# A change to a kernel

A Trainium2 kernel in raw Bass. Each change is traced through the code before it is run; then its result is given, and at the end why.

## The kernel

This version passes the check below. Parts that the changes do not touch are left out, as marked.

~~~python
from contextlib import ExitStack
import concourse.bass as bass
from concourse import mybir
F32 = mybir.dt.float32
F32R = mybir.dt.float32r
BF16 = mybir.dt.bfloat16
ALU = mybir.AluOpType
ACT = mybir.ActivationFunctionType
AX_X = mybir.AxisListType.X
P = 128
HEADS = 16
HD = 64
SEQ = 64
EXPERTS = 16
# ... lines 15 to 19 left out
def at_least(eng, sem, value):
    if isinstance(value, int) and value <= 0:
        return
    eng.wait_ge(sem, value)
def xattn_moe_kernel(nc, x, ctx_in, mask, Wq, Wk, Wv, Wo, bo, gate_w, w_gate, w_up, w_down,
                     ws_gate, ws_up, ws_down, out):
    batches = x.shape[0]
    PAIRS = batches // 2
    BODIES = PAIRS // 4
    GROUPS = PAIRS // 2
    GT = 2 * P
    BLOCKS = EXPERTS // 2 + 1
    QUADS = PAIRS // 4
    LAG = 3
    QT = 4 * P
    x_tiles = x.rearrange("(t b) s d -> (t b s) d", b=2).rearrange("(t p) d -> p t d", p=P)
    out_tiles = out.rearrange("(t b) s d -> (t b s) d", b=2).rearrange("(t p) d -> p t d", p=P)
    with ExitStack() as stack:
        def sb(name, shape, dt=F32):
            return stack.enter_context(nc.sbuf_tensor(name, shape, dt))
        def sem(name):
            return stack.enter_context(nc.semaphore(name))
        bank = [stack.enter_context(nc.psum_tensor(f"bank{i}", [P, 512], F32)) for i in range(8)]
        rot = bank[0:3]
# ... lines 44 to 49 stand in the diff
        r_lo = sb("r_lo", [P, 2, HEADS, GT], F32R)
        pt_hi = sb("pt_hi", [P, 8, P], F32R)
        pt_lo = sb("pt_lo", [P, 8, P], F32R)
        probs = sb("probs", [P, HEADS, SEQ])
        craw = sb("craw", [P, 2, 4, P])
# ... lines 55 to 61 left out
        m_hi = sb("m_hi", [P, HEADS, P], F32R)
        m_lo = sb("m_lo", [P, HEADS, P], F32R)
        b_hi = sb("b_hi", [P, HEADS, P], F32R)
        b_lo = sb("b_lo", [P, HEADS, P], F32R)
# ... lines 66 to 69 left out
        maskb = sb("maskb", [P, PAIRS, SEQ], BF16)
        tri = sb("tri", [P, SEQ])
        ident = sb("ident", [P, P])
        ident_b = sb("ident_b", [P, P], BF16)
        mask_u8 = sb("mask_u8", [2, PAIRS, SEQ], mask.dtype)
        half_of = sb("half_of", [2, P], BF16)
        bo_col = sb("bo_col", [P, 1])
        gw_row = sb("gw_row", [EXPERTS, P])
        gw_t = sb("gw_t", [P, EXPERTS])
# ... lines 79 to 86 left out
        mean2 = sb("mean2", [P, PAIRS, 1])
        var_eps2 = sb("var_eps2", [P, PAIRS, 1])
        rstd2 = sb("rstd2", [P, PAIRS, 1])
        minus_half = sb("minus_half", [P, 1, 1])
        row_max = sb("row_max", [P, HEADS])
        row_sum = sb("row_sum", [P, HEADS])
        nan_probe = sb("nan_probe", [P, HEADS])
        inv_raw = sb("inv_raw", [P, HEADS])
        inv = sb("inv", [P, HEADS])
        score = sb("score", [P, 4, EXPERTS + 8])
        best = sb("best", [P, 4, 8])
        taken = sb("taken", [P, 4, 8])
        marked = sb("marked", [P, 4, EXPERTS + 8])
        best_sum = sb("best_sum", [P, 4, 1])
        best_inv = sb("best_inv", [P, 4, 1])
        picked = sb("picked", [P, 4, EXPERTS])
# ... lines 103 to 118 stand in the diff
        sg = keys_flat[:, 4096:5632].rearrange("p (n t) -> p n t", n=3)
        hid = keys_flat[:, 5632:8192].rearrange("p (n t) -> p n t", n=5)
        place = lambda n: n % 4 if n < BLOCKS - 1 else 4
        y_t = craw_flat[:, 0:QT]
        out_sb = craw_flat[:, QT:2 * QT].rearrange("p (n d) -> p n d", n=4)
        logit_fix, logit, logit_inv, logit_silu = [
            xn[:].rearrange("p k e -> p (k e)")[:, 64 * k:64 * k + 64].rearrange("p (t e) -> p t e", e=EXPERTS)
            for k in range(4)]
        wd_hi = m_hi[:, 0:BLOCKS, :]
        wd_lo = m_lo[:, 0:BLOCKS, :]
# ... lines 129 to 134 left out
        probs_flat = probs[:].rearrange("p h k -> p (h k)")
        x2_f = probs_flat[:, 0:QT]
        xn2 = probs_flat[:, QT:2 * QT].rearrange("p (n d) -> p n d", n=4)
        flat3 = lambda ap: ap.rearrange("p n d -> p (n d)")
        ffn_parts = [(flat3(wg_hi[:]), flat3(wg_lo[:]), wg_raw), (flat3(wu_hi[:]), flat3(wu_lo[:]), wu_raw),
# ... lines 140 to 145 stand in the diff
        sel_made, mask_neg_made = sem("sel_made"), sem("mask_neg_made")
        m_done, m_hi_made, m_lo_made = sem("m_done"), sem("m_hi_made"), sem("m_lo_made")
        wot_done, wot_copied = sem("wot_done"), sem("wot_copied")
        b_done, b_hi_made, b_lo_made = sem("b_done"), sem("b_hi_made"), sem("b_lo_made")
        mask_spread, mask_made = sem("mask_spread"), sem("mask_made")
        ctx_hi_made, ctx_lo_made = sem("ctx_hi_made"), sem("ctx_lo_made")
        ct_done, ct_hi_made, ct_lo_made = sem("ct_done"), sem("ct_hi_made"), sem("ct_lo_made")
        keys_done, keys_copied = sem("keys_done"), sem("keys_copied")
        ln_step, var_made, rstd_made = sem("ln_step"), sem("var_made"), sem("rstd_made")
        xn_made, xt_done, xt_copied = sem("xn_made"), sem("xt_done"), sem("xt_copied")
        scores_done, max_made, shifted, exp_made = sem("scores_done"), sem("max_made"), sem("shifted"), sem("exp_made")
        sum_made, inv_step, inv_made, probs_made = sem("sum_made"), sem("inv_step"), sem("inv_made"), sem("probs_made")
        pt_done, pt_hi_made, pt_lo_made = sem("pt_done"), sem("pt_hi_made"), sem("pt_lo_made")
        pv_done, r_hi_made, r_lo_made = sem("pv_done"), sem("r_hi_made"), sem("r_lo_made")
        attn_done, attn_copied, attn_turned, x2_made = sem("attn_done"), sem("attn_copied"), sem("attn_turned"), sem("x2_made")
        ffn_hi_made, ffn_lo_made = sem("ffn_hi_made"), sem("ffn_lo_made")
        gwt_done, gwt_copied = sem("gwt_done"), sem("gwt_copied")
        sel_f_made = sem("sel_f_made")
        ln2_step, var2_made, rstd2_made = sem("ln2_step"), sem("var2_made"), sem("rstd2_made")
        xn2_made, x2t_done = sem("xn2_made"), sem("x2t_done")
        x2_hi_made, x2_f_made, x2_lo_made = sem("x2_hi_made"), sem("x2_f_made"), sem("x2_lo_made")
        logit_done, logit_step, logit_made, silu_of_logit = sem("logit_done"), sem("logit_step"), sem("logit_made"), sem("silu_of_logit")
        top_step, route_made, route_turned, route_copied = sem("top_step"), sem("route_made"), sem("route_turned"), sem("route_copied")
        fill_made, route_step = sem("fill_made"), sem("route_step")
        gate_done, up_done, silu_made, hid_made = sem("gate_done"), sem("up_done"), sem("silu_made"), sem("hid_made")
        prod_made, hid_hi_made, hid_lo_made = sem("prod_made"), sem("hid_hi_made"), sem("hid_lo_made")
        y_done, y_copied, y_turned, out_made, out_stored = sem("y_done"), sem("y_copied"), sem("y_turned"), sem("out_made"), sem("out_stored")
        block = stack.enter_context(nc.Block())
        def once(bank_):
            return bank_[:].rearrange("p (b a k) -> p b a k", a=2, k=SEQ)[:, :, 0, :]
        @block.sync
        def _(sp):
            def load_ctx(group, parity):
                for half in range(2):
# ... lines 180 to 196 stand in the diff
                        continue
                    group = 2 * i + parity
                    sp.wait_ge(ctx_lo_made, group + 1)
                    sp.wait_ge(ct_done, group + 1)
                    load_ctx(group + 2, parity)
            with sp.Fori(0, BODIES - 1) as i:
                body(i, False)
            sp.wait_ge(scores_done, 2 * (PAIRS - 2))
            sp.dma_start(wg_raw[:, 0:1024].rearrange("p (e m) -> p e m", m=MID),
                         w_gate.rearrange("e h m -> h e m")).then_inc(ffn_in, 16)
            sp.dma_start(wg_raw[:, 1024:1088], ws_gate).then_inc(ffn_in, 16)
            sp.dma_start(wg_raw[:, 1088:1152], ws_up).then_inc(ffn_in, 16)
            sp.dma_start(wu_raw.rearrange("p (e m) -> p e m", m=MID),
                         w_up.rearrange("e h m -> h e m")).then_inc(ffn_in, 16)
            sp.dma_start(wd_raw[:, 0:1024].rearrange("p (n d) -> p n d", d=P),
                         w_down.rearrange("(n a) m d -> (a m) n d", a=2)).then_inc(ffn_in, 16)
            sp.dma_start(wd_raw[0:MID, 1024:1152], ws_down).then_inc(ffn_in, 16)
            with sp.Fori(0, QUADS) as quad:
                sp.wait_ge(out_made, quad + 1)
                sp.dma_start(out_tiles[:, bass.ds(4 * quad, 4), :], out_sb).then_inc(out_stored, 16)
            sp.wait_ge(out_stored, 16 * QUADS)
        @block.gpsimd
        def _(pool):
# ... lines 220 to 224 left out
            step(nc.gpsimd.memset(ident[:], 0.0))
            step(nc.gpsimd.affine_select(out=ident[:], in_=ident[:], compare_op=ALU.not_equal, fill=1.0,
                                         base=0, pattern=[[-1, P]], channel_multiplier=1))
            nc.gpsimd.tensor_copy(ident_b[:], ident[:]).then_inc(consts_made, 1)
            step(nc.gpsimd.memset(tri[:], 0.0))
            for half in range(2):
                rows = tri[half * SEQ:(half + 1) * SEQ, :]
                nc.gpsimd.affine_select(out=rows, in_=rows, compare_op=ALU.is_ge, fill=MASKED, base=0,
                                        pattern=[[-1, SEQ]], channel_multiplier=1).then_inc(consts_made, 1)
            step(nc.gpsimd.memset(half_of[:], 1.0))
            step(nc.gpsimd.affine_select(out=half_of[:], in_=half_of[:], compare_op=ALU.is_ge, fill=0.0,
                                         base=0, pattern=[[1, P]], channel_multiplier=-SEQ))
            nc.gpsimd.affine_select(out=half_of[:], in_=half_of[:], compare_op=ALU.is_ge, fill=0.0,
                                    base=SEQ - 1, pattern=[[-1, P]], channel_multiplier=SEQ).then_inc(consts_made, 1)
            def split_ctx(group, parity, round_):
                at_least(pool, pv_done, 8 * (group - 1))
# ... lines 241 to 247 left out
            def normalise(pair):
                pool.wait_ge(inv_made, pair + 1)
                for half in range(2):
                    heads = slice(8 * half, 8 * half + 8)
                    nc.gpsimd.tensor_tensor(probs[:, heads, :], probs[:, heads, :],
# ... lines 253 to 287 left out
            def spread_ones():
# ... lines 289 to 291 left out
                for first_row in (0, EXPERTS):
# ... lines 293 to 318 left out
            def quad_body(quad, first, last):
                for n in range(BLOCKS):
# ... lines 321 to 323 left out
                    if n == 4 and first:
# ... lines 325 to 332 left out
                quad_body(quad, False, False)
            quad_body(QUADS - 1, False, True)
        @block.tensor
        def _(pe):
            def three(out_, a_hi, a_lo, b_hi_, b_lo_, start=True, stop=True):
# ... lines 338 to 374 stand in the diff
                    last = nc.tensor.transpose(rot[1][:, b * P:(b + 1) * P], craw[:, parity, b, :], ident[:])
                last.then_inc(ct_done, 1)
            def turn_x(group, into):
                pe.wait_ge(xn_made, group + 1)
                for k in range(2):
                    last = nc.tensor.transpose(into[:, k * P:(k + 1) * P], xn[:, k, :], ident[:])
                last.then_inc(xt_done, 1)
            def project_keys(j, into):
                for a in range(2):
                    h = 2 * j + a
                    last = three(into[:, a * GT:(a + 1) * GT], m_hi[:, h, :], m_lo[:, h, :], ct_hi[:], ct_lo[:])
                last.then_inc(keys_done, 1)
            def scores(pair, s):
                parity, r = s // 2, s % 2
                group = (pair - r) // 2 if isinstance(pair, int) else None
                for half in range(2):
                    at_least(pe, shifted, 2 * (pair - 1) + half + 1)
                    seen = maskb[:, bass.ds(pair, 1), :].to_broadcast([P, 8, SEQ])
                    nc.tensor.matmul(score_bank[half][:], ident_b[:], seen, start=True, stop=False,
                                     skip_group_check=True)
                    for b in range(2):
                        col = r * P + b * SEQ
                        last = nc.tensor.matmul(score_bank[half][b * SEQ:(b + 1) * SEQ, :],
                                                xt[:, parity, col:col + SEQ],
                                                keys[:, parity, 8 * half:8 * half + 8, col:col + SEQ],
                                                start=False, stop=True, skip_group_check=True)
                    last.then_inc(scores_done, 1)
            def turn_probs(pair, v, into):
                pe.wait_ge(probs_made, 2 * pair + v + 1)
                for k in range(4):
                    src = probs[:, 8 * v + 2 * k:8 * v + 2 * k + 2, :].rearrange("p h k -> p (h k)")
                    last = nc.tensor.transpose(into[:, k * P:(k + 1) * P], src, ident[:])
                last.then_inc(pt_done, 1)
            def probs_by_ctx(pair, s, b):
                parity, r = s // 2, s % 2
                for part in range(3):
                    w = c_lo if part == 1 else c_hi
                    m = pt_lo if part == 2 else pt_hi
                    for h2 in range(2):
                        if part == 0:
                            at_least(pe, r_lo_made, 4 * pair + 2 * b + h2 - 1)
                        rows = slice(h2 * SEQ, (h2 + 1) * SEQ)
                        last = nc.tensor.matmul(pv_bank[h2][:], w[rows, parity, 2 * r + b, :],
                                                m[rows, :, b * SEQ:(b + 1) * SEQ],
                                                start=(part == 0), stop=(part == 2))
                        if part == 2:
                            last.then_inc(pv_done, 1)
            def add_heads(group, parity, heads):
                for h in heads:
                    last = three(acc[:, 0:GT], b_hi[:, h, :], b_lo[:, h, :], r_hi[:, parity, h, :],
                                 r_lo[:, parity, h, :], start=(h == 0), stop=(h == HEADS - 1))
                if heads[-1] == HEADS - 1:
                    last.then_inc(attn_done, 1)
            def turn_attn(group, into):
                pe.wait_ge(attn_copied, group + 1)
                for k in range(2):
                    last = nc.tensor.transpose(into[:, k * P:(k + 1) * P], attn_t[:, k * P:(k + 1) * P], ident[:])
                last.then_inc(attn_turned, 1)
            gate_bank, up_bank, spread_bank, misc = bank[0:2], bank[2:4], bank[4:6], bank[6]
            def turn_x2(quad, into):
                pe.wait_ge(xn2_made, quad + 1)
                for k in range(4):
                    last = nc.tensor.transpose(into[:, k * P:(k + 1) * P], xn2[:, k, :], ident[:])
                last.then_inc(x2t_done, 1)
            def logits(quad, into):
                pe.wait_ge(x2_f_made, quad + 1)
                for k in range(4):
                    last = nc.tensor.matmul(into[:, k * EXPERTS:(k + 1) * EXPERTS], x2_f[:, k * P:(k + 1) * P],
                                            gw_t[:], start=True, stop=True)
                last.then_inc(logit_done, 1)
            def turn_route(quad, into):
                pe.wait_ge(route_made, quad + 1)
                at_least(pe, out_made, quad - 1)
                for k in range(4):
# ... lines 449 to 477 stand in the diff
                    group = 2 * i + parity
                    last_group = last and parity == 1
                    if not (last and s == 3):
                        if r == 0:
                            at_least(pe, keys_copied, 8 * group + 8)
                        else:
                            pe.wait_ge(xt_copied, group + 2)
                            pe.wait_ge(keys_copied, 8 * (group + 1) + 8)
                        scores(pair + 1, (s + 1) % 4)
                    at_least(pe, pt_lo_made, 2 * pair)
                    if r == 0:
                        if not last_group:
                            pe.wait_ge(keys_copied, 8 * (group + 1) + 3)
                        turn_probs(pair, 0, rot[0])
                        if not last_group:
                            pe.wait_ge(keys_copied, 8 * (group + 1) + 4)
                        turn_probs(pair, 1, rot[1])
                    else:
                        if not last_group:
                            pe.wait_ge(keys_copied, 8 * (group + 1) + 8)
                        else:
                            at_least(pe, x2_made, group - 2)
# ... lines 500 to 503 left out
                    after_first = not (first and parity == 0)
                    if after_first:
                        if r == 0:
                            pe.wait_ge(r_lo_made, 8 * group)
                            at_least(pe, attn_copied, group - 1)
# ... lines 509 to 512 left out
                        project_keys(5, rot[0])
                    if r == 1 and not last:
                        pe.wait_ge(ct_lo_made, group + 3)
                        project_keys(0, rot[1])
                        pe.wait_ge(pt_lo_made, 2 * pair + 1)
                        project_keys(1, rot[2])
# ... lines 519 to 524 stand in the diff
                    if r == 0 and not last_group:
                        project_keys(6, rot[1])
                        pe.wait_ge(keys_copied, 8 * (group + 1) + 5)
                        project_keys(7, rot[2])
                        pe.wait_ge(keys_copied, 8 * (group + 1) + 6)
                        turn_x(group + 1, rot[0])
                        if not last:
                            pe.wait_ge(keys_copied, 8 * (group + 1) + 7)
                            turn_ctx(group + 2, parity, i + 1)
                    if r == 1 and not last:
                        project_keys(2, rot[0])
                        pe.wait_ge(keys_copied, 8 * (group + 2) + 1)
                        project_keys(3, rot[1])
                    if r == 1 and not first:
                        pe.wait_ge(keys_copied, 8 * (group + 2) + 2) if not last else pe.wait_ge(pt_lo_made, 2 * pair + 1)
                        turn_attn(group - 2, rot[2])
                    if after_first:
                        add_heads(group - 1, 1 - parity, range(8 * r + 4, 8 * r + 8))
# ... lines 543 to 550 stand in the diff
                body(i, False, False)
            body(BODIES - 1, False, True)
            pe.wait_ge(x2_f_made, 1)
            turn_attn(GROUPS - 2, rot[1])
            def rest_of_attention():
                pe.wait_ge(r_lo_made, 4 * PAIRS)
                pe.wait_ge(attn_copied, GROUPS - 1)
                add_heads(GROUPS - 1, 1, range(HEADS))
            def up(quad, n):
# ... lines 560 to 563 left out
                if n < BLOCKS - 1:
                    at_least(pe, prod_made, step_no - 1 if n > 1 else step_no - 2)
                if isinstance(quad, int) and quad == 0 and n == 1:
                    pe.wait_ge(x2_made, GROUPS - 1)
                if n == BLOCKS - 1:
                    at_least(pe, hid_made, 8 * quad + n - 1)
# ... lines 570 to 574 left out
                at_least(pe, hid_made, 8 * quad + n - 1)
                three(up_bank[q][:], wu_hi[:, n, :], wu_lo[:, n, :], hi, lo)
            def spread(quad, n):
                q = n % 2
                if n == 0:
                    pe.wait_ge(route_copied, quad + 1)
                    pe.wait_ge(sel_made, 1)
                    at_least(pe, prod_made, BLOCKS * quad)
                nc.tensor.matmul(spread_bank[q][:], sel[:, n, :], route_t, start=True, stop=True
                                 ).then_inc(up_done, 1)
            def down(quad, n):
                rows = P if n < BLOCKS - 1 else MID
                if n == 0:
                    at_least(pe, y_copied, quad)
# ... lines 589 to 592 left out
                last = three(acc[:], wd_hi[0:rows, n, :], wd_lo[0:rows, n, :], hid_hi[0:rows, place(n)],
# ... lines 594 to 596 left out
            def quad_body(quad, first, last):
                for n in range(BLOCKS):
                    if n == 0:
                        pe.wait_ge(x2_lo_made, quad + 1)
                    if first and n == 1:
# ... lines 602 to 605 left out
                    if first and n == 0:
                        rest_of_attention()
                        up(quad, 1)
                        turn_route(0, score_bank[1])
                    elif n == 0:
                        turn_route(quad, misc)
# ... lines 612 to 615 left out
                    elif not first:
# ... lines 617 to 619 left out
                    if n == 1 and not last:
                        turn_x2(quad + 1, misc)
                    if n == 2 and not last:
                        logits(quad + 1, misc)
                    if n == 5 and not first:
                        turn_y(quad - 1, last)
            def continue_first(quad):
                pe.wait_ge(r_lo_made, 4 * PAIRS)
                turn_x2(quad + 1, misc)
                turn_attn(GROUPS - 1, acc[:, GT:2 * GT])
            def turn_y(quad, last):
# ... lines 631 to 633 left out
                for k in range(4):
                    ins = nc.tensor.transpose(misc[:, k * P:(k + 1) * P], y_t[:, k * P:(k + 1) * P], ident[:])
                ins.then_inc(y_turned, 1)
            pe.wait_ge(ffn_lo_made, 2)
            pe.wait_ge(pt_lo_made, 2 * PAIRS)
# ... lines 639 to 641 left out
            quad_body(QUADS - 1, False, True)
            for n in range(BLOCKS - LAG, BLOCKS):
                down(QUADS - 1, n)
            pe.wait_ge(out_made, QUADS - 1)
            turn_y(QUADS - 1, True)
# ... lines 647 to 662 stand in the diff
            def x_t(group, parity, src):
                act.wait_ge(xt_done, group + 1)
                at_least(act, scores_done, 4 * (group - 1))
                copy(xt[:, parity, :], src[:, 0:GT]).then_inc(xt_copied, 1)
            def keys_out(group, parity, j, src):
                act.wait_ge(keys_done, 8 * group + j + 1)
                if j == 0:
                    at_least(act, scores_done, 4 * (group - 1))
                copy(keys[:, parity, 2 * j:2 * j + 2, :].rearrange("p h t -> p (h t)"), src[:]
                     ).then_inc(keys_copied, 1)
            def exponentials(pair, half):
                act.wait_ge(shifted, 2 * pair + half + 1)
                part = probs[:, 8 * half:8 * half + 8, :]
                nc.scalar.activation(part, part, ACT.Exp, scale=HD ** -0.5).then_inc(exp_made, 1)
            def probs_t_high(pair, v, src):
                act.wait_ge(pt_done, 2 * pair + v + 1)
                if v == 0:
                    at_least(act, pv_done, 4 * pair)
                copy(pt_hi[:, 4 * v:4 * v + 4, :].rearrange("p h q -> p (h q)"), src[:]).then_inc(pt_hi_made, 1)
            def r_high(pair, s, b):
                parity, r = s // 2, s % 2
                for h2 in range(2):
                    act.wait_ge(pv_done, 4 * pair + 2 * b + h2 + 1)
                    col = r * P + b * SEQ
                    dst = r_hi[:, parity, :, col:col + SEQ].rearrange("p (n a) q -> p n a q", a=2)[:, :, h2, :]
                    copy(dst, pv_bank[h2][:].rearrange("p (n q) -> p n q", q=SEQ)).then_inc(r_hi_made, 1)
            def attn_out(group):
                act.wait_ge(attn_done, group + 1)
                at_least(act, attn_turned, group)
                nc.scalar.activation(attn_t[:], acc[:, 0:GT], ACT.Identity, bias=bo_col[:, 0:1]
# ... lines 693 to 709 stand in the diff
                copy(x2_f, src[:]).then_inc(x2_f_made, 1)
            def weight_high(k):
                hi, lo, raw = ffn_parts[k]
                act.wait_ge(ffn_in, 16 * 6)
                copy(hi, raw).then_inc(ffn_hi_made, 1)
            def body(i, first, last):
                for s in range(4):
# ... lines 717 to 719 left out
                    if r == 0 and not (first and parity == 0) and not (first and parity == 1):
# ... lines 721 to 727 left out
                    for j in range(4):
# ... lines 729 to 736 left out
                        if j < 2 and not (last and s == 3):
                            exponentials(pair + 1, j)
# ... lines 739 to 750 left out
            gate_bank, spread_bank = bank[0:2], bank[4:6]
# ... lines 752 to 754 left out
            def route_out(quad, src):
                act.wait_ge(route_turned, quad + 1)
                copy(route_t, src[0:2 * EXPERTS, :]).then_inc(route_copied, 1)
            def silu(quad, n):
# ... lines 759 to 761 left out
                at_least(act, prod_made, step_no - 2)
# ... lines 763 to 765 left out
            def hid_high(quad, n):
# ... lines 767 to 773 left out
                copy(hid_hi[0:rows, place(n)], hid[0:rows, place(n)]).then_inc(hid_hi_made, 1)
            def y_out(quad):
                act.wait_ge(y_done, quad + 1)
                copy(y_t, acc[:]).then_inc(y_copied, 1)
            def quad_body(quad, first, last):
                for n in range(BLOCKS):
                    if n == LAG and not first:
                        y_out(quad - 1)
                    silu(quad, n)
                    if first and n == 0:
                        attn_out(GROUPS - 1)
                        route_out(0, score_bank[1])
                    elif n == 0:
                        route_out(quad, misc)
                    if n == 1 and not last:
                        x2_high(quad + 1, misc)
                    if n > 0:
                        hid_high(quad, n - 1)
                    elif not first:
# ... lines 793 to 795 left out
            act.wait_ge(pv_done, 4 * PAIRS)
            act.wait_ge(sel_f_made, 1)
            copy(sel, sel_f).then_inc(sel_made, 1)
# ... lines 799 to 804 left out
            quad_body(QUADS - 1, False, True)
            hid_high(QUADS - 1, BLOCKS - 1)
            y_out(QUADS - 1)
        @block.vector
        def _(dve):
# ... lines 810 to 816 stand in the diff
                dve.wait_ge(sem_, value)
                nc.vector.memset(wait_cell[:], 0.0)
            def statistics(group):
                for k in range(2):
                    tile = flat(xall[:, bass.ds(2 * group + k, 1), :])
                    last = nc.vector.bn_stats(stats[:, k, :], tile)
                last.then_inc(ln_step, 1)
                wait_before(ln_step, 2 * group + 1)
                for k in range(2):
                    last = nc.vector.bn_aggr(mean_var[:, k, :], stats[:, k, :])
                last.then_inc(ln_step, 1)
                dve.wait_ge(ln_step, 2 * group + 2)
                nc.vector.tensor_scalar(var_eps[:, 0:2, :], mean_var[:, 0:2, 1:2], LN_EPS, None, ALU.add
                                        ).then_inc(var_made, 1)
            def layer_norm(group):
                dve.wait_ge(rstd_made, group + 1)
                at_least(dve, xt_done, group)
                for k in range(2):
                    tile = flat(xall[:, bass.ds(2 * group + k, 1), :])
# ... lines 836 to 857 stand in the diff
                dve.wait_ge(ct_hi_made, group + 1)
                sub(ct_lo[:].rearrange("p (b k) -> p b k", k=SEQ), once(rot[1]),
                    ct_hi[:].rearrange("p (b k) -> p b k", k=SEQ)).then_inc(ct_lo_made, 1)
            def maximum(pair, half):
                dve.wait_ge(scores_done, 2 * pair + half + 1)
                nc.vector.tensor_reduce(row_max[:, 8 * half:8 * half + 8],
                                        score_bank[half][:].rearrange("p (h k) -> p h k", k=SEQ), AX_X, ALU.max
                                        ).then_inc(max_made, 1)
            def shift(pair, half):
                heads = slice(8 * half, 8 * half + 8)
                dve.wait_ge(max_made, 2 * pair + half + 1)
                if half == 0:
                    at_least(dve, pt_done, 2 * pair)
                sub(probs[:, heads, :], score_bank[half][:].rearrange("p (h k) -> p h k", k=SEQ),
                    row_max[:, heads].unsqueeze(2).to_broadcast([P, 8, SEQ])).then_inc(shifted, 1)
            def sums(pair):
                for half in range(2):
                    heads = slice(8 * half, 8 * half + 8)
                    dve.wait_ge(exp_made, 2 * pair + half + 1)
                    nc.vector.tensor_reduce(row_sum[:, heads], probs[:, heads, :], AX_X, ALU.add
# ... lines 878 to 882 left out
                at_least(dve, probs_made, 2 * pair)
                nc.vector.scalar_tensor_tensor(inv[:], nan_probe[:], 0.0, inv_raw[:], ALU.mult, ALU.add
                                               ).then_inc(inv_made, 1)
            def probs_t_low(pair, v, src):
                dve.wait_ge(pt_hi_made, 2 * pair + v + 1)
                part = slice(4 * v, 4 * v + 4)
                sub(flat(pt_lo[:, part, :]), src[:], flat(pt_hi[:, part, :])).then_inc(pt_lo_made, 1)
            def r_low(pair, s, b):
                parity, r = s // 2, s % 2
                col = r * P + b * SEQ
                for h2 in range(2):
                    dve.wait_ge(r_hi_made, 4 * pair + 2 * b + h2 + 1)
                    pick = lambda t: t[:, parity, :, col:col + SEQ].rearrange("p (n a) q -> p n a q", a=2)[:, :, h2, :]
                    sub(pick(r_lo), pv_bank[h2][:].rearrange("p (n q) -> p n q", q=SEQ), pick(r_hi)
                        ).then_inc(r_lo_made, 1)
            def add_attn(group, src):
                dve.wait_ge(attn_turned, group + 1)
                tiles = xall[:, bass.ds(2 * group, 2), :]
                nc.vector.tensor_tensor(tiles, src[:, 0:GT].rearrange("p (t d) -> p t d", d=P), tiles, ALU.add
                                        ).then_inc(x2_made, 1)
            def statistics2(group):
                wait_before(x2_made, group + 1)
                for k in range(2):
                    last = nc.vector.bn_stats(stats2[:, k, :], flat(xall[:, bass.ds(2 * group + k, 1), :]))
# ... lines 907 to 915 left out
            def layer_norm2(quad):
                at_least(dve, x2t_done, quad)
                for k in range(4):
                    last = nc.vector.tensor_scalar(xn2[:, k, :], flat(xall[:, bass.ds(4 * quad + k, 1), :]),
                                                   flat(mean2[:, bass.ds(4 * quad + k, 1), :]),
# ... lines 921 to 927 stand in the diff
            for half in range(2):
# ... lines 929 to 934 stand in the diff
                    pair, parity, r = 4 * i + s, s // 2, s % 2
                    group = 2 * i + parity
                    more = not (last and s == 3)
                    if more:
                        maximum(pair + 1, 0)
# ... lines 940 to 943 left out
                    if last and s == 3:
                        dve.wait_ge(pt_done, 2 * PAIRS)
# ... lines 946 to 954 left out
                    if r == 1 and not first:
                        add_attn(group - 2, rot[2])
                    if r == 1 and not last:
                        layer_norm(group + 2)
                    r_low(pair, s, 1)
                    if r == 0 and not last:
                        statistics(group + 2)
# ... lines 962 to 967 stand in the diff
            up_bank, spread_bank, misc = bank[2:4], bank[4:6], bank[6]
            dve.wait_ge(fill_made, 4)
            def fix_logits(quad, src):
                z = src[:, 0:4 * EXPERTS].rearrange("p (t e) -> p t e", e=EXPERTS)
                dve.wait_ge(logit_done, quad + 1)
                nc.vector.tensor_scalar(logit_fix[:], z, 0.0, 1e-20, ALU.is_equal, ALU.mult).then_inc(logit_step, 1)
                dve.wait_ge(logit_step, 2 * quad + 1)
                at_least(dve, silu_of_logit, quad)
# ... lines 976 to 979 left out
            def pick_experts(quad):
# ... lines 981 to 983 left out
                real = score[:, :, 0:EXPERTS]
# ... lines 985 to 992 left out
            def mark_experts(quad):
                t0 = 8 * quad
                real = score[:, :, 0:EXPERTS]
# ... lines 996 to 1002 left out
                nc.vector.scalar_tensor_tensor(picked[:], marked[:, :, 0:EXPERTS], -3.0, real, ALU.is_lt, ALU.mult
                                               ).then_inc(top_step, 1)
                dve.wait_ge(top_step, t0 + 8)
            def split_route(quad):
                nc.vector.scalar_tensor_tensor(route[:], picked[:], TOP_SCALE,
                                               best_inv[:].to_broadcast([P, 4, EXPERTS]), ALU.mult, ALU.mult
                                               ).then_inc(route_step, 1)
                dve.wait_ge(route_step, 2 * quad + 1)
                at_least(dve, route_turned, quad)
                nc.vector.tensor_copy(route2[:, :, 0:EXPERTS], route[:]).then_inc(route_step, 1)
                dve.wait_ge(route_step, 2 * quad + 2)
                sub(route2[:, :, EXPERTS:2 * EXPERTS], route[:], route2[:, :, 0:EXPERTS]).then_inc(route_made, 1)
            def product(quad, n):
                step_no = BLOCKS * quad + n
                dve.wait_ge(silu_made, step_no + 1)
                at_least(dve, hid_lo_made, step_no - 3)
# ... lines 1019 to 1028 left out
            def add_experts(quad):
                dve.wait_ge(y_turned, quad + 1)
                at_least(dve, out_stored, 16 * quad)
                nc.vector.tensor_tensor(out_sb, misc[:].rearrange("p (t d) -> p t d", d=P),
                                        xall[:, bass.ds(4 * quad, 4), :], ALU.add).then_inc(out_made, 1)
# ... lines 1034 to 1084 left out
~~~

## The check

Each version is built for the chip and then run in the instruction-level simulator with its race detector on. The run must end, and the outputs must be finite and agree with the reference within bounds. A version can fail by a data race, a semaphore race, a deadlock, NaN or inf, wrong values, a read of memory that it has not written, or a refusal by the build. The simulator fills memory that was never written with NaN and refuses most reads of bytes that still belong to an earlier tile. The race detector takes semaphore waits and drains, with what follows from them, as order. Queue order serves between TensorE's matmuls and transposes, except in the row-tile case below; on another engine it does not order a compute instruction's write after an earlier compute instruction's read, whatever the distance. It also counts as data races, when nothing orders them, two engines on one PSUM bank and 32-partition quadrant, reads included; two matmuls from different row tiles of one tiling mode into one bank and quadrant; and two Pool instructions in which different Q7 cores both read or both write the same 16 partitions, the cores being counted from each operand's start partition. A wait on an engine's compute instruction covers its earlier compute instructions. Most reads of SBUF or PSUM bytes last written under another tensor's name are refused, padding included.

## Change 1, to the kernel above

~~~diff
--- before.py
+++ after.py
@@ -44,6 +44,7 @@
         score_bank = bank[3:5]
         pv_bank = bank[5:7]
         acc = bank[7]
+        b_bank = [pv_bank[0], pv_bank[1], acc, pv_bank[0]]
         xall = sb("xall", [P, PAIRS, P])
         keys = sb("keys", [P, 2, HEADS, GT])
         r_hi = sb("r_hi", [P, 2, HEADS, GT], F32R)
@@ -103,16 +104,19 @@
         route = sb("route", [P, 4, EXPERTS])
         route2 = sb("route2", [P, 4, 2 * EXPERTS], F32R)
         keys_flat = keys[:].rearrange("p a h t -> p (a h t)")
-        wq_s = keys_flat[0:HD, 0:2048].rearrange("p (h e) -> p h e", h=HEADS)
-        wk_s = keys_flat[0:HD, 2048:4096].rearrange("p (h e) -> p h e", h=HEADS)
-        wv_s = keys_flat[0:HD, 4096:6144].rearrange("p (h e) -> p h e", h=HEADS)
-        wo_t = keys_flat[0:HD, 6144:8192].rearrange("p (h e) -> p h e", h=HEADS)
-        mask_neg = keys_flat[0:2, 0:1024].bitcast(BF16).rearrange("b (t k) -> b t k", k=SEQ)
+        by_two = lambda ap: ap.rearrange("p (n e) -> p n e", e=P)
+        wq_s, wk_s, wo_s = by_two(keys_flat[:, 0:1024]), by_two(keys_flat[:, 1024:2048]), keys_flat[:, 2048:3072]
+        late_x = xall[:, PAIRS // 2:PAIRS, :].rearrange("p t d -> p (t d)")
+        wv_s, wo_t = by_two(late_x[:, 0:1024]), by_two(late_x[:, 1024:2048])
+        mask_neg = probs[:].rearrange("p h k -> p (h k)")[0:2, :].bitcast(BF16).rearrange("b (t k) -> b t k", k=SEQ)
+        heads_of = lambda c: range(8 * (c // 2) + c % 2, 8 * (c // 2) + 8, 2)
+        four_heads = lambda w, c: w[:, 8 * (c // 2):8 * (c // 2) + 8, :].rearrange(
+            "p (n a) e -> p n a e", a=2)[:, :, c % 2, :]
+        of_head = lambda w, h: w[(h % 2) * HD:(h % 2 + 1) * HD, h // 2, :]
         craw_flat = craw[:].rearrange("p a b e -> p (a b e)")
         sel_f = craw_flat[0:2 * EXPERTS, :].rearrange("p (n r) -> p n r", n=8)
         sel = pt_lo[0:2 * EXPERTS]
         route_t = pt_hi[0:2 * EXPERTS, 0:4, :].rearrange("p n t -> p (n t)")
-        wo_s = probs[:].rearrange("p h k -> p (h k)")
         wg_raw = keys_flat[:, 0:1152]
         wu_raw = keys_flat[:, 1152:2176]
         wd_raw = keys_flat[:, 2176:3328]
@@ -140,6 +144,7 @@
                      (flat3(wd_hi[:, 0:8, :]), flat3(wd_lo[:, 0:8, :]), wd_raw[:, 0:1024]),
                      (wd_hi[0:MID, 8, :], wd_lo[0:MID, 8, :], wd_raw[0:MID, 1024:1152])]
         wk_in, wo_in, x_first_in, x_rest_in = sem("wk_in"), sem("wo_in"), sem("x_first_in"), sem("x_rest_in")
+        x_late_in = sem("x_late_in")
         wv_in, mask_in, small_in, ffn_in = sem("wv_in"), sem("mask_in"), sem("small_in"), sem("ffn_in")
         ctx_landed = [sem("ctx_even_in"), sem("ctx_odd_in")]
         pool_step, consts_made = sem("pool_step"), sem("consts_made")
@@ -180,17 +185,17 @@
                     sp.dma_start(craw[half * SEQ:(half + 1) * SEQ, parity],
                                  ctx_in[bass.ds(4 * group, 4)].rearrange("b k e -> k b e")
                                  ).then_inc(ctx_landed[parity], 16)
-            sp.dma_start(wq_s, Wq.rearrange("(h d) e -> d h e", d=HD)).then_inc(wk_in, 16)
-            sp.dma_start(wk_s, Wk.rearrange("(h d) e -> d h e", d=HD)).then_inc(wk_in, 16)
+            sp.dma_start(wk_s, Wk.rearrange("(n p) e -> p n e", p=P)).then_inc(wk_in, 16)
+            sp.dma_start(wq_s, Wq.rearrange("(n p) e -> p n e", p=P)).then_inc(wk_in, 16)
+            load_ctx(0, 0)
             sp.dma_start(wo_s, Wo).then_inc(wo_in, 16)
-            sp.dma_start(wv_s, Wv.rearrange("(h d) e -> d h e", d=HD)).then_inc(wv_in, 16)
-            load_ctx(0, 0)
-            sp.dma_start(xall[:, 0:4, :], x_tiles[:, 0:4, :]).then_inc(x_first_in, 16)
+            sp.dma_start(wv_s, Wv.rearrange("(n p) e -> p n e", p=P)).then_inc(wv_in, 16)
             load_ctx(1, 1)
-            sp.dma_start(mask_u8[:], mask.rearrange("(t b) k -> b t k", b=2)).then_inc(mask_in, 16)
             sp.dma_start(bo_col[:], bo.rearrange("(d a) -> d a", a=1)).then_inc(small_in, 16)
             sp.dma_start(gw_row[:], gate_w).then_inc(small_in, 16)
-            sp.dma_start(xall[:, 4:PAIRS, :], x_tiles[:, 4:PAIRS, :]).then_inc(x_rest_in, 16)
+            sp.dma_start(xall[:, 4:PAIRS // 2, :], x_tiles[:, 4:PAIRS // 2, :]).then_inc(x_rest_in, 16)
+            sp.wait_ge(b_done, 4)
+            sp.dma_start(xall[:, PAIRS // 2:PAIRS, :], x_tiles[:, PAIRS // 2:PAIRS, :]).then_inc(x_late_in, 16)
             def body(i, last):
                 for parity in range(2):
                     if last:
@@ -338,37 +343,18 @@
                 nc.tensor.matmul(out_, a_hi, b_hi_, start=start, stop=False)
                 nc.tensor.matmul(out_, a_lo, b_hi_, start=False, stop=False)
                 return nc.tensor.matmul(out_, a_hi, b_lo_, start=False, stop=stop)
+            pe.wait_ge(consts_made, 4)
+            pe.wait_ge(mask_neg_made, 1)
+            for c in range(4):
+                nc.tensor.matmul(bank[c][:], half_of[:],
+                                 mask_neg.rearrange("b t k -> b (t k)")[:, 512 * c:512 * c + 512],
+                                 start=True, stop=True).then_inc(mask_spread, 1)
             pe.wait_ge(wk_in, 32)
             for c in range(4):
-                for j in range(4):
-                    h = 4 * c + j
-                    last = nc.tensor.matmul(bank[c][:, j * P:(j + 1) * P], wk_s[:, h, :], wq_s[:, h, :],
-                                            start=True, stop=True)
+                for k, h in enumerate(heads_of(c)):
+                    last = nc.tensor.matmul(bank[4 + c][:, k * P:(k + 1) * P], of_head(wk_s, h),
+                                            of_head(wq_s, h), start=True, stop=True)
                 last.then_inc(m_done, 1)
-            pe.wait_ge(wo_in, 16)
-            pe.wait_ge(consts_made, 4)
-            for c in range(4):
-                for j in range(4):
-                    h = 4 * c + j
-                    last = nc.tensor.transpose(bank[4 + c][0:HD, j * P:(j + 1) * P],
-                                               wo_s[:, h * HD:(h + 1) * HD], ident[:])
-                last.then_inc(wot_done, 1)
-            pe.wait_ge(wv_in, 16)
-            for c in range(4):
-                pe.wait_ge(m_lo_made, c + 1)
-                pe.wait_ge(wot_copied, c + 1)
-                for j in range(4):
-                    h = 4 * c + j
-                    last = nc.tensor.matmul(bank[c][:, j * P:(j + 1) * P], wv_s[:, h, :], wo_t[:, h, :],
-                                            start=True, stop=True)
-                last.then_inc(b_done, 1)
-            pe.wait_ge(mask_neg_made, 1)
-            for c in range(4):
-                nc.tensor.matmul(bank[4 + c][:], half_of[:],
-                                 mask_neg.rearrange("b t k -> b (t k)")[:, 512 * c:512 * c + 512],
-                                 start=True, stop=True).then_inc(mask_spread, 1)
-            pe.wait_ge(b_lo_made, 4)
-            pe.wait_ge(mask_made, 4)
             def turn_ctx(group, parity, round_):
                 pe.wait_ge(ctx_landed[parity], 32 * (round_ + 1))
                 for b in range(4):
@@ -449,29 +435,49 @@
                     last = nc.tensor.transpose(into[0:2 * EXPERTS, k * P:(k + 1) * P],
                                                route2[:, k, :].bitcast(F32), ident[:])
                 last.then_inc(route_turned, 1)
-            pe.wait_ge(small_in, 32)
-            nc.tensor.transpose(misc[:, 0:EXPERTS], gw_row[:], ident[0:EXPERTS, 0:EXPERTS]).then_inc(gwt_done, 1)
+            pe.wait_ge(mask_made, 2)
             turn_ctx(0, 0, 0)
             turn_x(0, rot[0])
+            pe.wait_ge(wo_in, 16)
+            for c in range(2):
+                pe.wait_ge(mask_made, 3 + c)
+                for n in range(4):
+                    k = 4 * c + n
+                    last = nc.tensor.transpose(bank[2 + c][:, n * P:(n + 1) * P], wo_s[:, k * P:(k + 1) * P],
+                                               ident[:])
+                last.then_inc(wot_done, 1)
             pe.wait_ge(ct_lo_made, 1)
             for j in range(8):
+                if j == 0:
+                    pe.wait_ge(wot_copied, 1)
                 if j == 1:
                     pe.wait_ge(xt_copied, 1)
-                if j == 2:
-                    pe.wait_ge(ct_lo_made, 1)
+                if j % 4 == 0:
+                    pe.wait_ge(m_lo_made, j // 2 + 2)
                 at_least(pe, keys_copied, j - 2)
                 project_keys(j, rot[(j + 2) % 3])
+            pe.wait_ge(small_in, 32)
+            nc.tensor.transpose(score_bank[1][:, 0:EXPERTS], gw_row[:], ident[0:EXPERTS, 0:EXPERTS]
+                                ).then_inc(gwt_done, 1)
             pe.wait_ge(keys_copied, 6)
             turn_ctx(1, 1, 0)
+            pe.wait_ge(keys_copied, 8)
+            pe.wait_ge(wot_copied, 2)
+            pe.wait_ge(gwt_copied, 1)
+            scores(0, 0)
             pe.wait_ge(ct_lo_made, 2)
             project_keys(0, rot[1])
-            pe.wait_ge(keys_copied, 7)
             project_keys(1, rot[2])
-            pe.wait_ge(keys_copied, 8)
             project_keys(2, rot[0])
-            scores(0, 0)
             pe.wait_ge(keys_copied, 9)
             project_keys(3, rot[1])
+            pe.wait_ge(wv_in, 16)
+            for c in range(4):
+                at_least(pe, b_lo_made, c - 2)
+                for k, h in enumerate(heads_of(c)):
+                    last = nc.tensor.matmul(b_bank[c][:, k * P:(k + 1) * P], of_head(wv_s, h),
+                                            of_head(wo_t, h), start=True, stop=True)
+                last.then_inc(b_done, 1)
             def body(i, first, last):
                 for s in range(4):
                     pair, parity, r = 4 * i + s, s // 2, s % 2
@@ -519,6 +525,8 @@
                     pe.wait_ge(pt_lo_made, 2 * pair + 2)
                     if r == 0:
                         pe.wait_ge(ctx_lo_made, group + 1)
+                    if first and s == 0:
+                        pe.wait_ge(b_lo_made, 4)
                     probs_by_ctx(pair, s, 0)
                     if last and s == 3:
                         turn_x2(0, rot[1])
@@ -543,8 +551,6 @@
                     if last and s == 3:
                         pe.wait_ge(shifted, 2 * PAIRS)
                         logits(0, score_bank[0])
-                    if first and s == 0:
-                        pe.wait_ge(gwt_copied, 1)
                     probs_by_ctx(pair, s, 1)
             body(0, True, False)
             with pe.Fori(1, BODIES - 1) as i:
@@ -647,16 +653,14 @@
         @block.scalar
         def _(act):
             copy = lambda dst, src: nc.scalar.activation(dst, src, ACT.Copy)
+            act.dma_start(mask_u8[:], mask.rearrange("(t b) k -> b t k", b=2)).then_inc(mask_in, 16)
+            act.dma_start(xall[:, 0:4, :], x_tiles[:, 0:4, :]).then_inc(x_first_in, 16)
             for c in range(4):
                 act.wait_ge(m_done, c + 1)
-                copy(m_hi[:, 4 * c:4 * c + 4, :].rearrange("p h e -> p (h e)"), bank[c][:]).then_inc(m_hi_made, 1)
-            for c in range(4):
-                act.wait_ge(wot_done, c + 1)
-                copy(wo_t[:, 4 * c:4 * c + 4, :].rearrange("p h e -> p (h e)"),
-                     bank[4 + c][0:HD, :]).then_inc(wot_copied, 1)
-            for c in range(4):
+                copy(four_heads(m_hi, c), by_two(bank[4 + c][:])).then_inc(m_hi_made, 1)
+            def b_high(c):
                 act.wait_ge(b_done, c + 1)
-                copy(b_hi[:, 4 * c:4 * c + 4, :].rearrange("p h e -> p (h e)"), bank[c][:]).then_inc(b_hi_made, 1)
+                copy(four_heads(b_hi, c), by_two(b_bank[c][:])).then_inc(b_hi_made, 1)
             def ctx_t_high(group):
                 act.wait_ge(ct_done, group + 1)
                 copy(ct_hi[:].rearrange("p (b k) -> p b k", k=SEQ), once(rot[1])).then_inc(ct_hi_made, 1)
@@ -693,17 +697,22 @@
                                      ).then_inc(attn_copied, 1)
             ctx_t_high(0)
             x_t(0, 0, rot[0])
+            for c in range(2):
+                act.wait_ge(wot_done, c + 1)
+                copy(wo_t[:, 4 * c:4 * c + 4, :].rearrange("p n e -> p (n e)"), bank[2 + c][:]).then_inc(wot_copied, 1)
             for j in range(8):
                 keys_out(0, 0, j, rot[(j + 2) % 3])
+            misc = bank[6]
+            act.wait_ge(gwt_done, 1)
+            copy(gw_t[:], score_bank[1][:, 0:EXPERTS]).then_inc(gwt_copied, 1)
             ctx_t_high(1)
             for j in range(4):
                 keys_out(1, 1, j, rot[(j + 1) % 3])
-            exponentials(0, 0)
-            exponentials(0, 1)
+                if j >= 2:
+                    exponentials(0, j - 2)
+            for c in range(4):
+                b_high(c)
             act.wait_ge(small_in, 32)
-            misc = bank[6]
-            act.wait_ge(gwt_done, 1)
-            copy(gw_t[:], misc[:, 0:EXPERTS]).then_inc(gwt_copied, 1)
             def x2_high(quad, src):
                 act.wait_ge(x2t_done, quad + 1)
                 copy(x2_hi[:, bass.ds(quad, 1), :].rearrange("p a t -> p (a t)"), src[:]).then_inc(x2_hi_made, 1)
@@ -810,7 +819,6 @@
             sub = lambda dst, a, b: nc.vector.tensor_tensor(dst, a, b, ALU.subtract)
             flat = lambda ap: ap.rearrange("p a b -> p (a b)")
             dve.wait_ge(mask_in, 16)
-            dve.wait_ge(m_done, 4)
             nc.vector.tensor_scalar(mask_neg, mask_u8[:], -1.0, -MASKED, ALU.add, ALU.mult
                                     ).then_inc(mask_neg_made, 1)
             def wait_before(sem_, value):
@@ -836,22 +844,17 @@
                     last = nc.vector.tensor_scalar(xn[:, k, :], tile, mean_var[:, k, 0:1], rstd[:, k, :],
                                                    ALU.subtract, ALU.mult)
                 last.then_inc(xn_made, 1)
-            dve.wait_ge(x_first_in, 16)
-            statistics(0)
-            layer_norm(0)
-            for c in range(4):
+            def m_low(c):
                 dve.wait_ge(m_hi_made, c + 1)
-                part = slice(4 * c, 4 * c + 4)
-                sub(flat(m_lo[:, part, :]), bank[c][:], flat(m_hi[:, part, :])).then_inc(m_lo_made, 1)
-            for c in range(4):
+                sub(four_heads(m_lo, c), by_two(bank[4 + c][:]), four_heads(m_hi, c)).then_inc(m_lo_made, 1)
+            def b_low(c):
                 dve.wait_ge(b_hi_made, c + 1)
-                part = slice(4 * c, 4 * c + 4)
-                sub(flat(b_lo[:, part, :]), bank[c][:], flat(b_hi[:, part, :])).then_inc(b_lo_made, 1)
+                sub(four_heads(b_lo, c), by_two(b_bank[c][:]), four_heads(b_hi, c)).then_inc(b_lo_made, 1)
             dve.wait_ge(consts_made, 4)
             for c in range(4):
                 dve.wait_ge(mask_spread, c + 1)
                 nc.vector.tensor_tensor(maskb[:, 8 * c:8 * c + 8, :],
-                                        bank[4 + c][:].rearrange("p (t k) -> p t k", k=SEQ),
+                                        bank[c][:].rearrange("p (t k) -> p t k", k=SEQ),
                                         tri[:].unsqueeze(1).to_broadcast([P, 8, SEQ]), ALU.add
                                         ).then_inc(mask_made, 1)
             def ctx_t_low(group):
@@ -921,7 +924,14 @@
                                                    flat(rstd2[:, bass.ds(4 * quad + k, 1), :]),
                                                    ALU.subtract, ALU.mult)
                 last.then_inc(xn2_made, 1)
+            dve.wait_ge(x_first_in, 16)
+            statistics(0)
+            m_low(0)
+            layer_norm(0)
+            m_low(1)
             ctx_t_low(0)
+            m_low(2)
+            m_low(3)
             statistics(1)
             layer_norm(1)
             ctx_t_low(1)
@@ -929,6 +939,8 @@
                 maximum(0, half)
                 shift(0, half)
             sums(0)
+            for c in range(4):
+                b_low(c)
             dve.wait_ge(x_rest_in, 16)
             def body(i, first, last):
                 for s in range(4):
@@ -962,6 +974,7 @@
                     if r == 1 and not first and not (last and s == 3):
                         statistics2(group - 2)
             body(0, True, False)
+            dve.wait_ge(x_late_in, 16)
             with dve.Fori(1, BODIES - 1) as i:
                 body(i, False, False)
             body(BODIES - 1, False, True)
~~~

### Trace

1. Hunks in order.
- Adds `b_bank` = banks 5, 6, 7, 5.
- `wq_s`, `wk_s`, `wo_s` become 128-partition views of `keys`; `wv_s`, `wo_t` move into late `xall`; `mask_neg` moves into `probs`; adds `heads_of`, `four_heads`, `of_head`.
- Adds `x_late_in`.
- Sync: loads reordered, mask and first x loads removed, late x load behind `b_done` 4.
- TensorE prologue: mask spread into banks 0-3, M into banks 4-7; the Wo and B blocks leave, with waits on `b_lo_made` 4 and `mask_made` 4.
- TensorE: Wo transposes into banks 2-3, gate transpose into bank 4, `scores(0, 0)` earlier, B matmuls last; the `keys_copied` 7 wait goes.
- Body: wait on `b_lo_made` 4 added; wait on `gwt_copied` removed.
- ScalarE: two DMAs, `b_high`, `wo_t` copies, `gw_t` copy from bank 4.
- VectorE: `m_done` 4 wait removed; `m_low`, `b_low` re-placed; mask read from banks 0-3; `x_late_in` wait.

2. Shapes. The four `maskb` chunks of 8 give PAIRS = 32, BODIES = 8. `late_x` is 16 × 128 = 2048 floats, exactly `wv_s` plus `wo_t`. `mask_neg` is 1024 floats, 2048 bf16, 32 × 64. `heads_of` gives 0,2,4,6; 1,3,5,7; 8,10,12,14; 9,11,13,15, and `four_heads` selects the same heads in that order. Weight row n·128+p belongs to head 2n + p//64, so `of_head` is right. Transposing `wo_s` columns k·128 onward puts head 2k on partitions 0-63 and head 2k+1 on 64-127 of block k, matching `of_head(wo_t, h)`. Values agree.

3. Row tiles in M. Even heads use partitions 0-63, odd heads 64-127. Each chunk has one parity: banks 4 and 6 get row tile 0, banks 5 and 7 get row tile 64. No bank gets both here.

4. Row tiles in B. Bank 5 takes c=0 (row tile 0) and c=3 (row tile 64). The Trainium skill, "PSUM — Partial Sum Buffer", states that different row tiles must not write one bank at once and that software has to order them. For c=3, `at_least(pe, b_lo_made, c - 2)` waits for 1; `b_low(0)` follows `b_high(0)`, which follows `b_done` 1. That orders c=3 after c=0 and after both readers. Across blocks, bank 5 held M c=1 (tile 64), bank 6 M c=2 (tile 0), bank 7 M c=3 (tile 64), and B c=0..2 use the opposite tiles with no wait in the loop. At j=4 `pe.wait_ge(m_lo_made, j // 2 + 2)` waits for 4, which follows `m_hi_made` 4 and `m_done` 4, so writers and readers are all finished.

5. Banks 0-2 after the mask spread. `turn_ctx(0)` writes bank 1 and `turn_x(0)` bank 0, behind `mask_made` 2. Wo c=0 writes bank 2 behind `mask_made` 3; c=1 writes bank 3 behind 4. Key projections go to banks 2, 0, 1, 2, 0, 1, 2, 0. j=0 waits `wot_copied` 1, j=1 `xt_copied` 1, j=2 is behind `ct_lo_made` 1, later ones behind `keys_copied` j−2. j=0..3 read heads 0-7 and need `m_lo_made` 2; j=4..7 need 4. Both waits match.

6. Banks 3 and 4. The gate transpose writes bank 4 after `m_lo_made` 4. `scores(0, 0)` writes banks 3 and 4 behind `wot_copied` 2 and `gwt_copied` 1, which replaces the removed body wait. It reads `maskb` (`mask_made` 4), `xt` (`xt_copied` 1), `keys` (`keys_copied` 8). `turn_ctx(1)` writes bank 1 after `keys_copied` 6, the copy of j=5. The dropped `keys_copied` 7 wait is covered by the earlier wait for 8; bank 1 is rewritten after `ct_lo_made` 2.

7. Weights inside `keys`. Is `wk_s`, `wq_s` or `wo_s` overwritten early? `keys_out(0, 0, j)` writes floats 512j to 512j+511, after `keys_done` j+1. That increment is on a TensorE matmul later than all M matmuls and Wo transposes, and such a wait covers the earlier ones. The DMA writes precede through `wk_in` 32 and `wo_in` 16.

8. `mask_neg` in `probs`. The old `m_done` wait guarded `wq_s`, which no longer overlaps. Nothing writes `probs` earlier now that `wo_s` has left it. The next write is `shift(0, 0)`, behind `max_made` and `scores_done` 1, a matmul later than the spread reads; the VectorE write itself precedes by `mask_neg_made`. The view keeps the tensor `probs`.

9. Late `xall`. `wv_s` is DMA-written (`wv_in` 16); `wo_t` is written by ScalarE (`wot_copied` 2, waited before scores). The late load waits `b_done` 4, which covers all B reads and, through TensorE's waits, both writes. The `x_rest_in` load covers tiles 4-15 only. Body 0 reaches `statistics(3)`, tiles 6-7, and `add_attn` is skipped when `first`. The wait on `x_late_in` 16 stands before the loop; tile 16 is first read by `statistics(8)` in body 3. Each new semaphore has one DMA. `load_ctx(2)` is only delayed behind `b_done` 4.

10. B readers against the body. `probs_by_ctx(0, 0, 0)` writes banks 5-6 behind `b_lo_made` 4, covering `b_high` and `b_low`. `add_heads` into bank 7 is skipped at parity 0 of body 0 and comes later. The second `probs_by_ctx` follows the same wait. ScalarE and VectorE reads of one bank are ordered by `m_hi_made` and `b_hi_made`; concurrent ones hit different banks.

11. Cycles. TensorE: spread needs `mask_neg_made` (only `mask_in`). VectorE then makes `mask_made` 1-4, `statistics(0)`, `m_low(0)`, `layer_norm(0)`, `m_low(1)`. `turn_ctx(0)` and `turn_x(0)` follow; ScalarE does `ctx_t_high(0)`, `x_t`, the `wo_t` copies; VectorE `ctx_t_low(0)`, `m_low(2)`, `m_low(3)`, none needing keys. `layer_norm(1)` needs `xt_done` 1, already given. ScalarE copies `gw_t`, then `ctx_t_high(1)`, whose `ct_done` 2 precedes scores. `ctx_t_low(1)` gives `ct_lo_made` 2 without scores. ScalarE order: keys j=0,1,2, exp half 0, keys j=3, exp half 1; `project_keys(3)` needs only `keys_copied` 9, and `shifted` needs only scores. B c=0..2 run freely; c=3 needs `b_low(0)`, after `sums(0)`, after both exponentials, all available. `b_high(3)` then follows. `probs_made` comes from GpSimd after `inv_made` 1, independent of B. The GpSimd placement of `split_ctx` and `rstd_made` is in lines left out; their inputs, context loads 0 and 1, are issued before the `b_done` wait.

12. Legality and same-engine neighbours. DMAs from ScalarE are plain copies without cast. Matmul operands share start partition 0 or 64, outputs are full 128 partitions. The strided `four_heads` outputs step within a partition. The `m_low` writes interleaved in the VectorE prologue go to a buffer distinct from those that `statistics`, `layer_norm` and `ctx_t_low` write, and each `m_low` waits on `m_hi_made`. No SBUF is added.

13. Weighing. No printed access is left unordered, no wait is unreachable, and the head mapping is consistent. The riskiest new access is B chunk 3 writing bank 5 from row tile 64 after chunk 0 from row tile 0; `at_least(pe, b_lo_made, c - 2)` closes it. The forecast is a pass.

Verdict before the run: it passes the check (chance of passing: 77 in 100).

### Result

The version passed the check.

## Why change 1 passed

A near version failed with a data race:

~~~text
PsumBankConflict: PSUM bank conflict (core 0): PE WRITE(bank4) and the earlier PE WRITE(bank4) both use PSUM bank 4, partitions 0-31, and nothing orders them: the earlier instruction is PE instruction #5 and engine PE is only synchronized with PE instructions through #0. PSUM collision: two Tensor Engine matmuls from different row tiles (stationary operands at SBUF partitions 0 and 64, tiling mode 64x128) write the same PSUM bank quadrant (partitions 0-127 and 0-127) without ordering. The PE array runs different row tiles of one tiling mode concurrently; on trn2 this is NRT error 1004 (PSUM_COLLISION) at 4 or more fp32 columns per matmul and silently wrong sums at 1-2 columns.
[cut]
~~~

From that version to this one:

~~~diff
--- before.py
+++ after.py
@@ -110,4 +110,7 @@
         wv_s, wo_t = by_two(late_x[:, 0:1024]), by_two(late_x[:, 1024:2048])
         mask_neg = probs[:].rearrange("p h k -> p (h k)")[0:2, :].bitcast(BF16).rearrange("b (t k) -> b t k", k=SEQ)
+        heads_of = lambda c: range(8 * (c // 2) + c % 2, 8 * (c // 2) + 8, 2)
+        four_heads = lambda w, c: w[:, 8 * (c // 2):8 * (c // 2) + 8, :].rearrange(
+            "p (n a) e -> p n a e", a=2)[:, :, c % 2, :]
         of_head = lambda w, h: w[(h % 2) * HD:(h % 2 + 1) * HD, h // 2, :]
         craw_flat = craw[:].rearrange("p a b e -> p (a b e)")
@@ -349,6 +352,6 @@
             pe.wait_ge(wk_in, 32)
             for c in range(4):
-                for h in range(4 * c, 4 * c + 4):
-                    last = nc.tensor.matmul(bank[4 + c][:, (h % 4) * P:(h % 4 + 1) * P], of_head(wk_s, h),
+                for k, h in enumerate(heads_of(c)):
+                    last = nc.tensor.matmul(bank[4 + c][:, k * P:(k + 1) * P], of_head(wk_s, h),
                                             of_head(wq_s, h), start=True, stop=True)
                 last.then_inc(m_done, 1)
@@ -450,6 +453,6 @@
                 if j == 1:
                     pe.wait_ge(xt_copied, 1)
-                if j % 2 == 0:
-                    pe.wait_ge(m_lo_made, j // 2 + 1)
+                if j % 4 == 0:
+                    pe.wait_ge(m_lo_made, j // 2 + 2)
                 at_least(pe, keys_copied, j - 2)
                 project_keys(j, rot[(j + 2) % 3])
@@ -472,6 +475,6 @@
             for c in range(4):
                 at_least(pe, b_lo_made, c - 2)
-                for h in range(4 * c, 4 * c + 4):
-                    last = nc.tensor.matmul(b_bank[c][:, (h % 4) * P:(h % 4 + 1) * P], of_head(wv_s, h),
+                for k, h in enumerate(heads_of(c)):
+                    last = nc.tensor.matmul(b_bank[c][:, k * P:(k + 1) * P], of_head(wv_s, h),
                                             of_head(wo_t, h), start=True, stop=True)
                 last.then_inc(b_done, 1)
@@ -655,8 +658,8 @@
             for c in range(4):
                 act.wait_ge(m_done, c + 1)
-                copy(m_hi[:, 4 * c:4 * c + 4, :].rearrange("p h e -> p (h e)"), bank[4 + c][:]).then_inc(m_hi_made, 1)
+                copy(four_heads(m_hi, c), by_two(bank[4 + c][:])).then_inc(m_hi_made, 1)
             def b_high(c):
                 act.wait_ge(b_done, c + 1)
-                copy(b_hi[:, 4 * c:4 * c + 4, :].rearrange("p h e -> p (h e)"), b_bank[c][:]).then_inc(b_hi_made, 1)
+                copy(four_heads(b_hi, c), by_two(b_bank[c][:])).then_inc(b_hi_made, 1)
             def ctx_t_high(group):
                 act.wait_ge(ct_done, group + 1)
@@ -844,10 +847,8 @@
             def m_low(c):
                 dve.wait_ge(m_hi_made, c + 1)
-                part = slice(4 * c, 4 * c + 4)
-                sub(flat(m_lo[:, part, :]), bank[4 + c][:], flat(m_hi[:, part, :])).then_inc(m_lo_made, 1)
+                sub(four_heads(m_lo, c), by_two(bank[4 + c][:]), four_heads(m_hi, c)).then_inc(m_lo_made, 1)
             def b_low(c):
                 dve.wait_ge(b_hi_made, c + 1)
-                part = slice(4 * c, 4 * c + 4)
-                sub(flat(b_lo[:, part, :]), b_bank[c][:], flat(b_hi[:, part, :])).then_inc(b_lo_made, 1)
+                sub(four_heads(b_lo, c), by_two(b_bank[c][:]), four_heads(b_hi, c)).then_inc(b_lo_made, 1)
             dve.wait_ge(consts_made, 4)
             for c in range(4):
~~~

The delicate place is the new 128-partition weight layout. `of_head` takes `w[(h % 2) * HD:(h % 2 + 1) * HD, h // 2, :]`, so even heads are row tile 0 and odd heads row tile 64.

The near version looped `for h in range(4 * c, 4 * c + 4)`, so heads 0 to 3 alternated tiles into `bank[4 + c]` with no wait. The message fits this: bank 4, stationary operands at partitions 0 and 64. After four spread matmuls, #5 is likely one of the first M matmuls; the heads are not named. The B loop had the same shape; no run shows it failing.

The rule comes from the message and from the Trainium skill, "PSUM — Partial Sum Buffer": software must keep different row tiles off one bank at the same time.

`heads_of(c)` gives each bank one parity: 0,2,4,6; 1,3,5,7; 8,10,12,14; 9,11,13,15. `four_heads` puts them back in place. A chunk pair now covers eight heads, so `m_lo_made` is awaited at 2 and 4. Bank 5 takes both tiles in B (c=0, c=3), and `at_least(pe, b_lo_made, c - 2)` orders them. The earlier kernel kept every head on partitions `0:HD`, a single row tile. A chip run of this version: not run.

The trace in hindsight. Steps 3 and 4 decided it: one parity per bank in M, the `b_lo_made` wait for bank 5, and `m_lo_made` 4 between M and B. The near version's message confirms that step 3 tested the real hazard.

One clause of step 11 is false: it names context loads 0 and 1 as the inputs of both `split_ctx` and `rstd_made`. The `rstd` that `layer_norm` awaits through `rstd_made` belongs to the statistics of `xall`, whose first tiles come from the ScalarE load counted by `x_first_in`. That load does not wait on `b_done` either, so the conclusion holds.

Step 2 inferred PAIRS = 32 from the four `maskb` chunks of 8, since the shapes are not printed. Step 8's claim about earlier writers of `probs`, step 10's order in the body and step 11's placement of `split_ctx` and `rstd_made` rested on left-out lines. The pass settles these for the check: no race, no cycle, correct values.

To carry over. When a change packs two 64-row operands onto partitions 0 and 64, list the row tile of every matmul into each PSUM bank. Each bank and quadrant needs a single row tile of one tiling mode, or a wait or an explicit drain between writes from different tiles of that mode, because TensorE queue order does not serve across row tiles of one tiling mode.
